# A change to a kernel

A Trainium2 kernel in Tile for eight cores. Each change is traced through the code before it is run; then its result is given, and at the end why.

## The inputs

From the reference program:

~~~python
kernel_name = 'mk_prb_d1_jaxref_r8_0d6f52'
_drawn_inputs = setup_float32
def setup_float32(seed: int=0):
    np.random.seed(seed)
    _w = jnp.asarray
    def _L0_attn_setup():
        import jax, jax.numpy as jnp
        import numpy as np
        DIM_IN, DIM_K, DIM_V, N_QUERY = (128, 128, 128, 8)
        def _kaiming_uniform(key, shape):
            fan_in = shape[-2] if len(shape) > 1 else shape[-1]
            gain = 1.0 / np.sqrt(3.0)
            bound = gain * np.sqrt(3.0 / fan_in)
            return jax.random.uniform(key, shape, jnp.float32, -bound, bound)
        key = jax.random.key(0)
        kx, kq, kk, kv, ko = jax.random.split(key, 5)
        x = jax.random.normal(kx, (4, 256, DIM_IN), dtype=jnp.float32)
        proj_q = _kaiming_uniform(kq, (N_QUERY, DIM_IN, DIM_K))
        proj_k = _kaiming_uniform(kk, (DIM_IN, DIM_K))
        proj_v = _kaiming_uniform(kv, (DIM_IN, DIM_V))
        proj_o = _kaiming_uniform(ko, (N_QUERY, DIM_IN, DIM_V))
        return {'x': x, 'proj_q': proj_q, 'proj_k': proj_k, 'proj_v': proj_v, 'proj_o': proj_o}
    _L0_attn_in = _L0_attn_setup()
    def _L0_ffn_setup():
        import jax, jax.numpy as jnp
        import numpy as np
        A, M, H = (4, 128, 128)
        E, N = (8, 512)
        key = jax.random.key(0)
        kx, k1, k2 = jax.random.split(key, 3)
        x = jax.random.normal(kx, (A, M, H), dtype=jnp.float32)
        w1 = jax.random.normal(k1, (E, H, N), dtype=jnp.float32) * 0.02
        w2 = jax.random.normal(k2, (E, N, H), dtype=jnp.float32) * 0.02
        return {'x': x, 'w1': w1, 'w2': w2}
    _L0_ffn_in = _L0_ffn_setup()
    _d = {'L0_attn_x': _L0_attn_in['x'], 'L0_attn_proj_q': _L0_attn_in['proj_q'], 'L0_attn_proj_k': _L0_attn_in['proj_k'], 'L0_attn_proj_v': _L0_attn_in['proj_v'], 'L0_attn_proj_o': _L0_attn_in['proj_o'], 'L0_ffn_w1': _L0_ffn_in['w1'], 'L0_ffn_w2': _L0_ffn_in['w2']}
    _x0 = _d['L0_attn_x']
    _d['L0_attn_x'] = jax.random.normal(jax.random.fold_in(jax.random.key(0), 1), (8, 1024, 128), dtype=_x0.dtype)
    del _x0
    return _d
def setup_float32(seed=0):
    import zlib
    import numpy as np
    out = dict(_drawn_inputs(seed))
    spreads = {}
    factors = {}
    for name, (base, spread) in spreads.items():
        noise = np.random.default_rng([zlib.crc32(name.encode()), seed]).standard_normal(out[name].shape)
        drawn = base * np.exp(spread * noise) if base else spread * noise
        out[name] = jnp.asarray(drawn.astype(out[name].dtype))
    for name, factor in factors.items():
        out[name] = (out[name] * factor).astype(out[name].dtype)
    return out
def setup_inputs():
    return {k: jnp.asarray(v).astype(jnp.bfloat16) for k, v in setup_float32(0).items()}
~~~

## The kernel

This version passes the check below.

~~~python
from contextlib import ExitStack
import concourse.bass as bass
from concourse import mybir
from concourse.libnrt import PhysicalAddress, get_dma_mask_from_physical, logical_to_physical_core_id
from concourse.masks import make_identity
BF = mybir.dt.bfloat16
F32 = mybir.dt.float32
ACT = mybir.ActivationFunctionType
ALU = mybir.AluOpType
ET = mybir.EngineType
CORES = ("core_a", "core_b", "hbm")
NH = 8
NB = 8
CB = 2
NC = NB // CB
CQ = CB * 128
SHIFT = 50.0
LIMIT = 110.0 ** 2
AX = mybir.AxisListType.X
GROUP = [list(range(8))]
def input_shard_spec():
    return {
        "L0_attn_x": (CORES, None, None),
        "L0_ffn_w1": (CORES, None, None),
        "L0_ffn_w2": (CORES, None, None),
    }
def kernel(tc, ins, outs):
    nc = tc.nc
    x = ins["L0_attn_x"][0].rearrange("(p j) d -> p j d", j=NB)
    wq, wk = ins["L0_attn_proj_q"], ins["L0_attn_proj_k"]
    wv, wo = ins["L0_attn_proj_v"], ins["L0_attn_proj_o"]
    w1, w2 = ins["L0_ffn_w1"][0], ins["L0_ffn_w2"][0]
    out = outs[0][:, :, :].rearrange("r (p j) d -> p r (j d)", j=NB)
    with ExitStack() as ctx:
        const = ctx.enter_context(tc.sbuf_pool(name="const", bufs=1))
        ptp = ctx.enter_context(tc.sbuf_pool(name="ptp", bufs=4))
        small = ctx.enter_context(tc.sbuf_pool(name="small", bufs=4))
        ring = ctx.enter_context(tc.psum_pool(name="ring", bufs=3))
        accp = ctx.enter_context(tc.psum_pool(name="accp", bufs=2))
        def ctile(shape, dt, name):
            return const.tile(shape, dt, name=name)
        xt = ctile([128, NB, 128], BF, "xt")
        wk_t = ctile([128, 128], BF, "wk_t")
        wv_t = ctile([128, 128], BF, "wv_t")
        wo_t = ctile([128, 4, 2, 128], BF, "wo_t")
        wq_t = ctile([128, NH, 128], BF, "wq_t")
        w1_t = ctile([128, 512], BF, "w1_t")
        w2_t = ctile([128, 4, 128], BF, "w2_t")
        wor = wo[:, :, :].rearrange("(a two) d v -> a (two d) v", two=2).rearrange("a (p e) v -> p a e v", e=2)
        wqr = wq[:, :, :].rearrange("h d k -> d h k")
        nc.sync.dma_start(out=xt[:, 0:4], in_=x[:, 0:4])
        nc.scalar.dma_start(out=xt[:, 4:8], in_=x[:, 4:8])
        nc.sync.dma_start(out=wo_t[:], in_=wor)
        nc.scalar.dma_start(out=wv_t[:], in_=wv[:, :])
        nc.scalar.preload_act_table_set("natural_log_exp_and_others")
        nc.sync.dma_start(out=wk_t[:], in_=wk[:, :])
        nc.sync.dma_start(out=wq_t[:, 0:4], in_=wqr[:, 0:4])
        nc.sync.dma_start(out=wq_t[:, 4:8], in_=wqr[:, 4:8])
        nc.sync.dma_start(out=w1_t[:], in_=w1[:, :])
        nc.sync.dma_start(out=w2_t[:], in_=w2[:, :].rearrange("(c n) h -> n c h", n=128))
        warm = ctile([128, 512], BF, "warm")
        nc.vector.memset(warm[:], 0.0)
        eps_t = ctile([128, 1], F32, "eps_t")
        nc.vector.memset(eps_t[:], 1e-5)
        ident = ctile([128, 128], BF, "ident")
        make_identity(nc, ident[:])
        va = ctile([128, NB, NH, 130], BF, "va")
        nc.gpsimd.memset(va[:, :, :, 128:129], 1.0)
        ones = ctile([128, 1], BF, "ones")
        nc.vector.memset(ones[:], 1.0)
        mean_w = ctile([128, 1], BF, "mean_w")
        nc.vector.memset(mean_w[:], 1.0 / 512)
        xn = ctile([128, NB, 128], BF, "xn")
        xnT = ctile([128, NB, 128], BF, "xnT")
        xnTf = xnT[:].rearrange("p j t -> p (j t)")
        kT = ctile([128, NB, 128], BF, "kT")
        qT = ctile([128, NH, 1024], BF, "qT")
        sq = ctile([128, NH, 1024], BF, "sq")
        sqk = ctile([128, 1024], BF, "sqk")
        safe = ctile([128, 4], F32, "safe")
        good = ctile([128, 1], mybir.dt.int32, "good")
        xbar = ctile([128, 1], BF, "xbar")
        nkbar = ctile([128, 1], F32, "nkbar")
        yacc = ctile([128, NB, 128], F32, "yacc")
        yout = ctile([128, NB, 128], BF, "yout")
        every = ctile([128, NC, 8, CQ], BF, "every")
        woT = ctile([128, 1152], BF, "woT")
        bw = ctile([128, NH, 128], BF, "bw")
        ge = ctile([128, 128], BF, "ge")
        gall = ctile([128, 8, 128], BF, "gall")
        g_t = ctile([128, 128], BF, "g_t")
        def slot(dt=F32):
            return ring.tile([128, 1024], dt, name="slot", tag="slot")
        def flat(ap):
            return ap.rearrange("p a b -> p (a b)")
        cc = ctx.enter_context(tc.collective(replica_groups=GROUP, shared_outs=[gall[:], every[:]], sems=1 + NC))
        ctx.enter_context(tc.manual_schedule(engines={ET.PE, ET.Activation, ET.DVE, ET.SP}))
        st = ctile([128, NB, 6], F32, "st")
        mv = ctile([128, NB, 2], F32, "mv")
        lnv = ctile([128, NB], F32, "lnv")
        rstd = ctile([128, NB], F32, "rstd")
        def stats(js):
            for j in js:
                nc.vector.bn_stats(st[:, j], xt[:, j])
        def aggr(js):
            for j in js:
                nc.vector.bn_aggr(mv[:, j], st[:, j])
            sl = slice(js[0], js[-1] + 1)
            nc.scalar.activation(lnv[:, sl], mv[:, sl, 1], ACT.Ln, bias=eps_t[:])
            nc.scalar.activation(rstd[:, sl], lnv[:, sl], ACT.Exp, scale=-0.5)
        def apply(js):
            for j in js:
                nc.vector.tensor_scalar(xn[:, j], xt[:, j], mv[:, j, 0:1], rstd[:, j:j + 1],
                                        ALU.subtract, ALU.mult)
        def transposes(u):
            xps[u] = slot(BF)
            for i in range(4):
                nc.tensor.transpose(xps[u][:, i * 128:(i + 1) * 128], xn[:, 4 * u + i], ident[:])
        def evac_transposes(u):
            nc.vector.tensor_copy(xnTf[:, u * 512:(u + 1) * 512], xps[u][:, 0:512])
        xps = {}
        def evac_to(eng, dst, src):
            if eng == "a":
                nc.scalar.copy(dst, src)
            else:
                nc.vector.tensor_copy(dst, src)
        def wo_transposes(u):
            ps = slot(BF)
            if u == 0:
                nc.tensor.transpose(ps[:, 0:128], wv_t[:], ident[:])
            for i in range(4):
                nc.tensor.transpose(ps[:, 128 + i * 128:256 + i * 128], wo_t[:, 2 * u + i // 2, i % 2], ident[:])
            if u == 0:
                nc.scalar.copy(woT[:, 0:640], ps[:, 0:640])
            else:
                nc.vector.tensor_copy(woT[:, 640:1152], ps[:, 128:640])
        def bw_half(u):
            ps = slot()
            rhs = woT[:, 128 + u * 512:640 + u * 512].rearrange("v (a e p) -> v a p e", a=2, e=2)
            nc.tensor.matmul(ps[:, 0:512], woT[:, 0:128], rhs, start=True, stop=True)
            evac_to("v" if u else "a", flat(bw[:, 4 * u:4 * u + 4]), ps[:, 0:512])
        ps = slot()
        for i in range(7):
            nc.tensor.matmul(ps[:, 0:512], warm[:, 0:128], warm[:], start=True, stop=True)
        stats(range(0, 4))
        aggr(range(0, 4))
        stats(range(4, 8))
        wo_transposes(0)
        apply(range(0, 4))
        transposes(0)
        bw_half(0)
        aggr(range(4, 8))
        evac_transposes(0)
        kps = accp.tile([128, 512], F32, name="acc", tag="acc")
        for j in range(4):
            nc.tensor.matmul(kps[:, 0:1], xn[:, j], mean_w[:], start=(j == 0), stop=(j == 3))
        nc.vector.tensor_copy(xbar[:], kps[:, 0:1])
        nc.tensor.matmul(kps[:, 1:2], wk_t[:], xbar[:], start=True, stop=True)
        nc.vector.tensor_scalar(nkbar[:], kps[:, 1:2], -1.0, None, ALU.mult)
        items = []
        def keys(u):
            ps = accp.tile([128, 512], F32, name="acc", tag="acc")
            nc.tensor.matmul(ps[:], wk_t[:], xnTf[:, u * 512:(u + 1) * 512], start=True, stop=True)
            nc.scalar.activation(flat(kT[:, 4 * u:4 * u + 4]), ps[:], ACT.Identity, bias=nkbar[:])
        def square(eng, dst, src):
            eng.tensor_tensor(dst, src, src, ALU.mult)
        def q_item(c, u, eng, sq_eng=None):
            def fill(ps):
                for i in range(4):
                    nc.tensor.matmul(ps[:, i * CQ:(i + 1) * CQ], wq_t[:, 4 * u + i], xnTf[:, c * CQ:(c + 1) * CQ],
                                     start=True, stop=True)
            def evac(ps):
                q = qT[:, 4 * u:4 * u + 4, c * CQ:(c + 1) * CQ]
                evac_to(eng, q, ps[:].rearrange("p (h q) -> p h q", h=4))
                if sq_eng:
                    square(sq_eng, sq[:, 4 * u:4 * u + 4, c * CQ:(c + 1) * CQ], q)
            items.append((fill, evac, None))
        def v_item(t, u, eng):
            def fill(ps):
                for i in range(2):
                    nc.tensor.matmul(ps[:, i * 512:(i + 1) * 512], xnT[:, 2 * t + i], flat(bw[:, 4 * u:4 * u + 4]),
                                     start=True, stop=True)
            def evac(ps):
                evac_to(eng, va[:, 2 * t:2 * t + 2, 4 * u:4 * u + 4, 0:128],
                        ps[:].rearrange("p (j h d) -> p j h d", j=2, h=4))
            items.append((fill, evac, None))
        def run(item):
            ps = slot()
            item[0](ps)
            item[1](ps)
        nm = ctile([128, 5], BF, "nm")
        nmax = ctile([128, 5], F32, "nmax")
        def norms(ps, col, blocks):
            n = len(blocks)
            for i, b in enumerate(blocks):
                nc.tensor.matmul(ps[:, i:i + 1], b, ones[:], start=True, stop=True)
            nc.vector.reduce_max(nm[:, col:col + 1], ps[:, 0:n], axis=AX)
        def decide(ps, cols):
            n = len(cols)
            for i, c in enumerate(cols):
                nc.tensor.matmul(ps[:, 128 + i * 128:256 + i * 128], nm[:, c:c + 1].to_broadcast([128, 128]), ident[:],
                                 start=True, stop=True)
            nc.vector.reduce_max(nmax[:, cols[0]:cols[-1] + 1],
                                 ps[:, 128:128 + n * 128].rearrange("p (k t) -> p k t", k=n), axis=AX)
            k = cols[-1] - 1
            nc.vector.tensor_scalar(safe[:, k:k + 1], nmax[:, k + 1:k + 2], nmax[:, 0:1], LIMIT, ALU.mult, ALU.is_le)
        def q_squares(h0, h1, c):
            return [sq[:, h, q * 128:(q + 1) * 128] for h in range(h0, h1) for q in range(c * CB, (c + 1) * CB)]
        def bound_items(k, blocks):
            items.append((lambda ps: norms(ps, k + 1, blocks), lambda ps: None, None))
            items.append((lambda ps: decide(ps, [k + 1]), lambda ps: None, None))
        accs = {}
        def s_item(h, c, s):
            state = {}
            def fill(ps):
                for i in range(4):
                    nc.tensor.matmul(ps[:, i * CQ:(i + 1) * CQ], kT[:, s * 4 + i], qT[:, h, c * CQ:(c + 1) * CQ],
                                     start=True, stop=True)
            def evac(ps):
                state["pt"] = pt = ptp.tile([128, 4, CQ], BF, name="pt", tag="pt")
                nc.scalar.activation(flat(pt[:]), ps[:], ACT.Exp, bias=-SHIFT, scale=safe[:, c + h // 4:c + h // 4 + 1] if c == 0 else (safe[:, 2:3] if c == 1 else 1.0))
            def post():
                pt = state["pt"]
                if s == 0:
                    accs[h, c] = accp.tile([128, 512], F32, name="acc", tag="acc")
                acc = accs[h, c]
                for i in range(4):
                    kb = s * 4 + i
                    for qb in range(CB):
                        nc.tensor.matmul(acc[:, qb * 129:(qb + 1) * 129], pt[:, i, qb * 128:(qb + 1) * 128],
                                         va[:, kb, h, 0:129], start=(kb == 0 and qb == 0),
                                         stop=(kb == NB - 1 and qb == CB - 1), skip_group_check=True)
                if s == 1:
                    finish(h, c)
            items.append((fill, evac, post))
        def ffn_fill(ps):
            for j in range(NB):
                nc.tensor.matmul(ps[:, j * 128:(j + 1) * 128], xnT[:, j], g_t[:], start=True, stop=True)
        def ffn_item():
            def evac(ps):
                nc.vector.tensor_tensor(flat(yacc[:, 0:CB]), ps[:, 0:CQ], flat(yacc[:, 0:CB]), ALU.add)
                nc.vector.tensor_tensor(flat(yacc[:, CB:NB]), ps[:, CQ:1024], flat(xt[:, CB:NB]), ALU.add)
            items.append((ffn_fill, evac, None))
        def slow_path():
            ps = slot()
            ffn_fill(ps)
            nc.vector.tensor_tensor(flat(yacc[:]), ps[:], flat(xt[:]), ALU.add)
            m = ctile([128, 1], F32, "slow_m")
            r = ctile([128, 1], F32, "slow_r")
            pb = ctile([128, NB, 128], BF, "slow_p")
            pT = ctile([128, NB, 128], BF, "slow_pT")
            vh = ctile([128, NB, 130], BF, "slow_v")
            qh = ctile([128, 1024], BF, "slow_q")
            with tc.For_i(0, NH) as h:
                nc.vector.tensor_copy(vh[:], va[:, :, bass.ds(h, 1), :].rearrange("p k o d -> p k (o d)"))
                nc.vector.tensor_copy(qh[:], qT[:, bass.ds(h, 1), :].rearrange("p o q -> p (o q)"))
                for b in range(NB):
                    ps = slot()
                    for u in range(2):
                        nc.tensor.matmul(ps[:, u * 512:(u + 1) * 512], qh[:, b * 128:(b + 1) * 128],
                                         flat(kT[:, 4 * u:4 * u + 4]), start=True, stop=True)
                    nc.vector.reduce_max(m[:], ps[:], axis=AX, negate=True)
                    nc.scalar.activation(flat(pb[:]), ps[:], ACT.Exp, bias=m[:])
                    pp = slot(BF)
                    for kb in range(NB):
                        nc.tensor.transpose(pp[:, kb * 128:(kb + 1) * 128], pb[:, kb], ident[:])
                    nc.vector.tensor_copy(flat(pT[:]), pp[:])
                    acc = accp.tile([128, 512], F32, name="acc", tag="acc")
                    for kb in range(NB):
                        nc.tensor.matmul(acc[:, 0:129], pT[:, kb], vh[:, kb, 0:129],
                                         start=(kb == 0), stop=(kb == NB - 1))
                    nc.vector.reciprocal(r[:], acc[:, 128:129])
                    nc.vector.scalar_tensor_tensor(yacc[:, b], acc[:, 0:128], r[:], yacc[:, b], ALU.mult, ALU.add)
            nc.vector.tensor_copy(yout[:, 0:CB], yacc[:, 0:CB])
            nc.vector.memset(kT[:], 0.0)
            nc.vector.memset(va[:, :, :, 0:128], 0.0)
        def finish(h, c):
            acc = accs.pop((h, c))
            rl = small.tile([128, CB], F32, name="rl", tag="rl")
            a = acc[:, 0:CB * 129].rearrange("p (j d) -> p j d", j=CB)
            nc.vector.reciprocal(rl[:], a[:, :, 128])
            for i in range(CB):
                b = c * CB + i
                prev = xt[:, b] if c == 0 and h == 0 else yacc[:, b]
                nc.vector.scalar_tensor_tensor(yout[:, b] if h == NH - 1 else yacc[:, b],
                                               a[:, i, 0:128], rl[:, i:i + 1], prev, ALU.mult, ALU.add)
            if h == NH - 1 and c > 0:
                if c == 1:
                    gather(0)
                gather(c)
        def ffn_weights():
            w1T = ctile([128, 4, 128], BF, "w1T")
            ps = slot(BF)
            for c in range(4):
                nc.tensor.transpose(ps[:, c * 128:(c + 1) * 128], w1_t[:, c * 128:(c + 1) * 128], ident[:])
            nc.vector.tensor_copy(flat(w1T[:]), ps[:, 0:512])
            def second():
                ps = slot()
                for c in range(4):
                    nc.tensor.matmul(ps[:, 0:128], w1T[:, c], w2_t[:, c], start=(c == 0), stop=(c == 3))
                nc.vector.tensor_copy(ge[:], ps[:, 0:128])
                inc = cc.remote_dma_broadcast_einops(gall[:], ge[:], remote_sem=cc.sems[0], repeat="R p f -> S p R f")
                cc.wait_inc(cc.sems[0], inc, acquire=[gall[:]])
            def third():
                gs = ctile([128, 4, 128], F32, "gs")
                nc.vector.tensor_tensor(gs[:], gall[:, 0:4], gall[:, 4:8], ALU.add)
                nc.vector.tensor_tensor(gs[:, 0:2], gs[:, 0:2], gs[:, 2:4], ALU.add)
                nc.vector.tensor_tensor(g_t[:], gs[:, 0], gs[:, 1], ALU.add)
            second.third = third
            return second
        def gather(c):
            mine = flat(yout[:, c * CB:(c + 1) * CB])
            cols = slice(c * CQ, (c + 1) * CQ)
            nc.sync.dma_start(out=out[:, 0, cols], in_=mine)
            for arm in tc.SwitchCoreId([ET.Pool, ET.SP], n=256):
                rank = arm.logical % 8
                phys = [logical_to_physical_core_id(arm.logical - rank + r, arm.node_id_4) for r in range(8)]
                root = [p for p in range(128) if physical(p, arm.node_id_4) == arm.logical - rank][0]
                masks = {}
                for r in range(1, 8):
                    p = [p for p in range(128) if physical(p, arm.node_id_4) == arm.logical - rank + r][0]
                    masks[r] = get_dma_mask_from_physical(p, root)
                if rank == 0:
                    total = sum(bin(m).count("1") for m in masks.values())
                    cc.wait_inc(cc.sems[1 + c], total, acquire=[every[:, c]])
                    nc.sync.dma_start(out=out[:, 1:8, cols], in_=every[:, c, 1:8])
                else:
                    pa = PhysicalAddress.from_phys(root, node_id=arm.node_id_4)
                    cc.remote_dma(every[:, c, rank], mine, remote_sem=cc.sems[1 + c],
                                  pid=pa.pnc, routing_id=pa.rid, dma_engine_mask=masks[rank])
        def physical(p, node):
            from concourse.libnrt import physical_to_logical_core_id
            return physical_to_logical_core_id(p, node)
        keys(0)
        apply(range(4, 8))
        q_item(0, 0, "a")
        run(items.pop())
        v_item(0, 0, "a")
        first_v = items.pop()
        vps = slot()
        first_v[0](vps)
        transposes(1)
        evac_transposes(1)
        keys(1)
        square(nc.vector, sq[:, 0:4, 0:CQ], qT[:, 0:4, 0:CQ])
        square(nc.vector, sqk[:], flat(kT[:]))
        first_v[1](vps)
        v_item(1, 0, "a")
        run(items.pop())
        bps = accp.tile([128, 512], F32, name="acc", tag="acc")
        norms(bps, 1, q_squares(0, 4, 0))
        norms(bps, 0, [sqk[:, i * 128:(i + 1) * 128] for i in range(8)])
        wo_transposes(1)
        decide(bps, [0, 1])
        bw_half(1)
        s_item(0, 0, 0)
        v_item(2, 0, "v")
        v_item(3, 0, "v")
        s_item(0, 0, 1)
        q_item(0, 1, "a", nc.vector)
        s_item(1, 0, 0)
        s_item(1, 0, 1)
        v_item(0, 1, "v")
        s_item(2, 0, 0)
        v_item(1, 1, "a")
        s_item(2, 0, 1)
        bound_items(1, q_squares(4, 8, 0))
        v_item(2, 1, "v")
        s_item(3, 0, 0)
        v_item(3, 1, "v")
        s_item(3, 0, 1)
        s_item(4, 0, 0)
        q_item(1, 0, "v", nc.gpsimd)
        s_item(4, 0, 1)
        s_item(5, 0, 0)
        q_item(1, 1, "v", nc.gpsimd)
        s_item(5, 0, 1)
        s_item(6, 0, 0)
        s_item(6, 0, 1)
        ffn_item()
        s_item(7, 0, 0)
        bound_items(2, q_squares(0, 8, 1))
        s_item(7, 0, 1)
        for h in range(NH):
            s_item(h, 1, 0)
            if h < 4:
                q_item(2 + h // 2, h % 2, "v", nc.gpsimd)
            s_item(h, 1, 1)
            if h == 6:
                bound_items(3, q_squares(0, 8, 2) + q_squares(0, 8, 3))
        check_at = len(items) - 1
        for c in range(2, NC):
            for h in range(NH):
                s_item(h, c, 0)
                s_item(h, c, 1)
        D = 2
        n = len(items)
        for i in range(n + D):
            if i < n:
                fill, evac, _ = items[i]
                ps = slot()
                fill(ps)
                evac(ps)
            if i == check_at:
                nc.vector.tensor_reduce(safe[:, 3:4], safe[:], axis=AX, op=ALU.min)
                nc.vector.tensor_copy(good[:], safe[:, 3:4])
                ok = nc.values_load(good[0:1, 0:1], min_val=0, max_val=1)
                with tc.If(ok == 0, preferred_fallthrough_block=False):
                    slow_path()
            if i >= D and items[i - D][2]:
                items[i - D][2]()
            if i == 10:
                second = ffn_weights()
            if i == 12:
                second()
            if i == 24:
                second.third()
~~~

## The check

Each version is built for the chip and then run in the instruction-level simulator with its race detector on. The run must end, and the outputs must be finite and agree with the reference within bounds. A version can fail by a data race, a semaphore race, a deadlock, NaN or inf, wrong values, a read of memory that it has not written, or a refusal by the build. The simulator fills memory that was never written with NaN and refuses most reads of bytes that still belong to an earlier tile. Tile gives a tile its slot at its first write; tiles of one tag take their slots in the order in which the code first writes them, while other ready work may be reordered; a deadlock over slots is found when the kernel is built. The race detector takes semaphore waits and drains, with what follows from them, as order. Queue order serves between TensorE's matmuls and transposes, except in the row-tile case below; on another engine it does not order a compute instruction's write after an earlier compute instruction's read, whatever the distance. It also counts as data races, when nothing orders them, two engines on one PSUM bank and 32-partition quadrant, reads included; two matmuls from different row tiles of one tiling mode into one bank and quadrant; and two Pool instructions in which different Q7 cores both read or both write the same 16 partitions, the cores being counted from each operand's start partition. A wait on an engine's compute instruction covers its earlier compute instructions. Most reads of SBUF or PSUM bytes last written under another tensor's name are refused, padding included.

## Change 1, to the kernel above

~~~diff
--- before.py
+++ after.py
@@ -148,8 +148,8 @@
         wo_transposes(0)
         apply(range(0, 4))
         transposes(0)
+        aggr(range(4, 8))
         bw_half(0)
-        aggr(range(4, 8))
         evac_transposes(0)
         kps = accp.tile([128, 512], F32, name="acc", tag="acc")
         for j in range(4):
@@ -175,14 +175,14 @@
                 if sq_eng:
                     square(sq_eng, sq[:, 4 * u:4 * u + 4, c * CQ:(c + 1) * CQ], q)
             items.append((fill, evac, None))
-        def v_item(t, u, eng):
+        def v_item(g, t, eng):
             def fill(ps):
-                for i in range(2):
-                    nc.tensor.matmul(ps[:, i * 512:(i + 1) * 512], xnT[:, 2 * t + i], flat(bw[:, 4 * u:4 * u + 4]),
+                for i in range(4):
+                    nc.tensor.matmul(ps[:, i * 256:(i + 1) * 256], xnT[:, 4 * t + i], flat(bw[:, 2 * g:2 * g + 2]),
                                      start=True, stop=True)
             def evac(ps):
-                evac_to(eng, va[:, 2 * t:2 * t + 2, 4 * u:4 * u + 4, 0:128],
-                        ps[:].rearrange("p (j h d) -> p j h d", j=2, h=4))
+                evac_to(eng, va[:, 4 * t:4 * t + 4, 2 * g:2 * g + 2, 0:128],
+                        ps[:].rearrange("p (j h d) -> p j h d", j=4, h=2))
             items.append((fill, evac, None))
         def run(item):
             ps = slot()
@@ -190,25 +190,27 @@
             item[1](ps)
         nm = ctile([128, 5], BF, "nm")
         nmax = ctile([128, 5], F32, "nmax")
-        def norms(ps, col, blocks):
+        def norms(ps, col, blocks, at=0, start=True):
             n = len(blocks)
             for i, b in enumerate(blocks):
-                nc.tensor.matmul(ps[:, i:i + 1], b, ones[:], start=True, stop=True)
-            nc.vector.reduce_max(nm[:, col:col + 1], ps[:, 0:n], axis=AX)
-        def decide(ps, cols):
+                nc.tensor.matmul(ps[:, at + i:at + i + 1], b, ones[:], start=start, stop=True, skip_group_check=not start)
+            nc.vector.reduce_max(nm[:, col:col + 1], ps[:, at:at + n], axis=AX)
+        def decide(ps, cols, at=0, start=True):
             n = len(cols)
             for i, c in enumerate(cols):
-                nc.tensor.matmul(ps[:, 128 + i * 128:256 + i * 128], nm[:, c:c + 1].to_broadcast([128, 128]), ident[:],
-                                 start=True, stop=True)
+                nc.tensor.matmul(ps[:, at + i * 128:at + 128 + i * 128], nm[:, c:c + 1].to_broadcast([128, 128]),
+                                 ident[:], start=start, stop=True, skip_group_check=not start)
             nc.vector.reduce_max(nmax[:, cols[0]:cols[-1] + 1],
-                                 ps[:, 128:128 + n * 128].rearrange("p (k t) -> p k t", k=n), axis=AX)
+                                 ps[:, at:at + n * 128].rearrange("p (k t) -> p k t", k=n), axis=AX)
             k = cols[-1] - 1
             nc.vector.tensor_scalar(safe[:, k:k + 1], nmax[:, k + 1:k + 2], nmax[:, 0:1], LIMIT, ALU.mult, ALU.is_le)
         def q_squares(h0, h1, c):
             return [sq[:, h, q * 128:(q + 1) * 128] for h in range(h0, h1) for q in range(c * CB, (c + 1) * CB)]
-        def bound_items(k, blocks):
-            items.append((lambda ps: norms(ps, k + 1, blocks), lambda ps: None, None))
-            items.append((lambda ps: decide(ps, [k + 1]), lambda ps: None, None))
+        SPARE = CB * 129
+        hooks = {}
+        def bound_hooks(k, blocks, at, then):
+            hooks[at] = lambda acc: norms(acc, k + 1, blocks, SPARE, False)
+            hooks[then] = lambda acc: decide(acc, [k + 1], SPARE, False)
         accs = {}
         def s_item(h, c, s):
             state = {}
@@ -230,6 +232,8 @@
                         nc.tensor.matmul(acc[:, qb * 129:(qb + 1) * 129], pt[:, i, qb * 128:(qb + 1) * 128],
                                          va[:, kb, h, 0:129], start=(kb == 0 and qb == 0),
                                          stop=(kb == NB - 1 and qb == CB - 1), skip_group_check=True)
+                if (h, c, s) in hooks:
+                    hooks[h, c, s](acc)
                 if s == 1:
                     finish(h, c)
             items.append((fill, evac, post))
@@ -252,7 +256,7 @@
             vh = ctile([128, NB, 130], BF, "slow_v")
             qh = ctile([128, 1024], BF, "slow_q")
             with tc.For_i(0, NH) as h:
-                nc.vector.tensor_copy(vh[:], va[:, :, bass.ds(h, 1), :].rearrange("p k o d -> p k (o d)"))
+                nc.vector.tensor_copy(vh[:, :, 0:129], va[:, :, bass.ds(h, 1), 0:129].rearrange("p k o d -> p k (o d)"))
                 nc.vector.tensor_copy(qh[:], qT[:, bass.ds(h, 1), :].rearrange("p o q -> p (o q)"))
                 for b in range(NB):
                     ps = slot()
@@ -331,8 +335,8 @@
         def physical(p, node):
             from concourse.libnrt import physical_to_logical_core_id
             return physical_to_logical_core_id(p, node)
+        apply(range(4, 8))
         keys(0)
-        apply(range(4, 8))
         q_item(0, 0, "a")
         run(items.pop())
         v_item(0, 0, "a")
@@ -341,53 +345,50 @@
         first_v[0](vps)
         transposes(1)
         evac_transposes(1)
+        square(nc.vector, sqk[:, 0:512], flat(kT[:, 0:4]))
         keys(1)
         square(nc.vector, sq[:, 0:4, 0:CQ], qT[:, 0:4, 0:CQ])
-        square(nc.vector, sqk[:], flat(kT[:]))
-        first_v[1](vps)
-        v_item(1, 0, "a")
-        run(items.pop())
+        square(nc.vector, sqk[:, 512:1024], flat(kT[:, 4:8]))
         bps = accp.tile([128, 512], F32, name="acc", tag="acc")
         norms(bps, 1, q_squares(0, 4, 0))
-        norms(bps, 0, [sqk[:, i * 128:(i + 1) * 128] for i in range(8)])
-        wo_transposes(1)
-        decide(bps, [0, 1])
-        bw_half(1)
+        norms(bps, 0, [sqk[:, i * 128:(i + 1) * 128] for i in range(8)], 64)
+        decide(bps, [0, 1], 128)
+        first_v[1](vps)
         s_item(0, 0, 0)
+        v_item(0, 1, "v")
+        s_item(0, 0, 1)
+        s_item(1, 0, 0)
+        q_item(0, 1, "a", nc.vector)
+        s_item(1, 0, 1)
+        v_item(1, 0, "v")
+        s_item(2, 0, 0)
+        v_item(1, 1, "v")
+        s_item(2, 0, 1)
+        bound_hooks(1, q_squares(4, 8, 0), (2, 0, 0), (3, 0, 0))
+        s_item(3, 0, 0)
         v_item(2, 0, "v")
-        v_item(3, 0, "v")
-        s_item(0, 0, 1)
-        q_item(0, 1, "a", nc.vector)
-        s_item(1, 0, 0)
-        s_item(1, 0, 1)
-        v_item(0, 1, "v")
-        s_item(2, 0, 0)
-        v_item(1, 1, "a")
-        s_item(2, 0, 1)
-        bound_items(1, q_squares(4, 8, 0))
+        s_item(3, 0, 1)
         v_item(2, 1, "v")
-        s_item(3, 0, 0)
-        v_item(3, 1, "v")
-        s_item(3, 0, 1)
         s_item(4, 0, 0)
         q_item(1, 0, "v", nc.gpsimd)
         s_item(4, 0, 1)
+        v_item(3, 0, "v")
         s_item(5, 0, 0)
-        q_item(1, 1, "v", nc.gpsimd)
+        v_item(3, 1, "v")
         s_item(5, 0, 1)
+        q_item(1, 1, "a", nc.gpsimd)
         s_item(6, 0, 0)
         s_item(6, 0, 1)
+        bound_hooks(2, q_squares(0, 8, 1), (6, 0, 0), (7, 0, 0))
+        s_item(7, 0, 0)
         ffn_item()
-        s_item(7, 0, 0)
-        bound_items(2, q_squares(0, 8, 1))
         s_item(7, 0, 1)
         for h in range(NH):
             s_item(h, 1, 0)
             if h < 4:
                 q_item(2 + h // 2, h % 2, "v", nc.gpsimd)
             s_item(h, 1, 1)
-            if h == 6:
-                bound_items(3, q_squares(0, 8, 2) + q_squares(0, 8, 3))
+        bound_hooks(3, q_squares(0, 8, 2) + q_squares(0, 8, 3), (5, 1, 0), (6, 1, 0))
         check_at = len(items) - 1
         for c in range(2, NC):
             for h in range(NH):
@@ -401,14 +402,19 @@
                 ps = slot()
                 fill(ps)
                 evac(ps)
+            if i >= D and items[i - D][2]:
+                items[i - D][2]()
             if i == check_at:
-                nc.vector.tensor_reduce(safe[:, 3:4], safe[:], axis=AX, op=ALU.min)
-                nc.vector.tensor_copy(good[:], safe[:, 3:4])
                 ok = nc.values_load(good[0:1, 0:1], min_val=0, max_val=1)
                 with tc.If(ok == 0, preferred_fallthrough_block=False):
                     slow_path()
-            if i >= D and items[i - D][2]:
-                items[i - D][2]()
+            if i == check_at - 1:
+                nc.vector.tensor_reduce(safe[:, 3:4], safe[:], axis=AX, op=ALU.min)
+                nc.vector.tensor_copy(good[:], safe[:, 3:4])
+            if i == 3:
+                wo_transposes(1)
+            if i == 5:
+                bw_half(1)
             if i == 10:
                 second = ffn_weights()
             if i == 12:
~~~

### Trace

1. Hunks in order.
 - `aggr(range(4, 8))` moves ahead of `bw_half(0)`.
 - `v_item(g, t, eng)`: head pair g, key blocks 4t..4t+3, ring slot in four 256-column pieces.
 - `norms` and `decide` gain `at` and `start`; `bound_items` becomes `bound_hooks`, working in acc columns from `SPARE = CB * 129` = 258.
 - `post` calls hooks before `finish`.
 - The slow path copies 129 of `va`'s 130 columns into `vh`.
 - `apply` goes before `keys(0)`; `sqk` is squared in halves; `bps` uses columns 0, 64 and 128; `first_v[1]` comes later.
 - The item list is reordered.
 - In the loop, the post precedes the check, the reduction runs at `check_at - 1`, and `wo_transposes(1)` and `bw_half(1)` run at i = 3 and 5.

2. `aggr` move. DVE runs `bn_aggr` on `st[:, 4..7]`, already written by `stats(range(4, 8))`; ACT runs Ln and Exp into columns 4..7. `apply(range(4, 8))` still follows both. `xps[0]` holds a ring slot across `bw_half(0)`, whose tile takes the third slot (warm, wo, xps0, bw: warm is done). Closed.

3. `v_item` indices. For g=0, t=0: i=0 writes columns 0:256 from `xnT[:, 0]` and i=3 writes 768:1024 from `xnT[:, 3]`; no piece crosses the 512-column bank edge. Two pieces share a bank, each start=True and complete; the second start clears bits, not data, as the Trainium skill's PSUM page states. Evacuation `(j h d)` with j=4, h=2 fits `va[:, 0:4, 0:2, 0:128]`. The first fill reads `xnT` blocks 0..3 only, written by `evac_transposes(0)`, and `bw[:, 0:2]` from `bw_half(0)`. Closed.

4. New item indices: 0 s(0,0,0), 1 v(0,1), 2 s(0,0,1), 3 s(1,0,0), 4 q(0,1), 5 s(1,0,1), 6 v(1,0), 7 s(2,0,0), 8 v(1,1), 9 s(2,0,1), 10 s(3,0,0), 11 v(2,0), 12 s(3,0,1), 13 v(2,1), 14 s(4,0,0), 15 q(1,0), 16 s(4,0,1), 17 v(3,0), 18 s(5,0,0), 19 v(3,1), 20 s(5,0,1), 21 q(1,1), 22 s(6,0,0), 23 s(6,0,1), 24 s(7,0,0), 25 ffn, 26 s(7,0,1). The c=1 items run 27..46, so `check_at` = 46.

5. Does any post read `va` before its v item? A post runs two trips later. s(0,0,0) posts at 2 with `first_v`; s(0,0,1) at 4 needs v(0,1) at 1; s(2,0,0) at 9 needs v(1,0) at 6; s(2,0,1) at 11 needs item 8; s(4,0,0) at 16 needs item 11; s(4,0,1) at 18 needs 13; s(6,0,0) at 24 needs 17; s(6,0,1) at 25 needs 19. Items with g=2 read `bw[:, 4:6]`, made at i=5 from `woT[:, 640:1152]`, made at i=3; the earliest is item 11. Column 128 of `va` comes from the Pool memset. All ordered by data.

6. Does the fill of ffn at 25 see `g_t`? `second.third()` is emitted at the end of i=24, one trip earlier. Its evacuation updates `yacc[:, 0:2]`, begun by finish(0,0) at i=4, and writes `yacc[:, 2:8]`, first read by finish(0,1) at 31. finish(7,0) at 28 reads the sum. Closed, with one trip to spare.

7. Hooks and `safe`. Bound 1: norms after s(2,0,0), i=9, on `sq` heads 4..7 written in item 4; decide after s(3,0,0), i=12, writes `safe[:, 1]`; s(4,0,0) reads it at 14. Bound 2: norms at 24 reads `sq` c=1 from items 15 and 21 (Pool squares, SBUF only); decide at 26 writes `safe[:, 2]`; s(0,1,0) reads it at 27. Bound 3: s(5,1,0) is item 41, norms at 43, `sq` c=2 and 3 from items 28, 31, 34 and 37; decide at 45 for item 43 writes `safe[:, 3]`. The reduction at i=45 stands after the post in the loop, so it sees all four columns. `values_load` at 46 follows `good`.

8. Do hook matmuls damage the open sums? acc is 512 F32, one bank; the sums fill 0..257. Norms fill 258..265, 258..273 or 258..289; decide fills 258..385. The group's only start=True is kb=0, qb=0, which clears the whole bank's bits; hooks run after it with start=False, so the spare columns have clear bits and are overwritten. Every norms and decide pair uses different accs: (2,0) and (3,0), (6,0) and (7,0), (5,1) and (6,1), so no spare column is written twice within one clear. The s=1 matmuls add only in 0..257, whose bits remain set. `reduce_max` reads exactly the columns written. Could DVE's read meet PE's s=1 writes in the bank? It is one tile, and Tile serialises two engines on the same bank of one tensor. The hook matmuls carry `skip_group_check=True`, as the sums do. Closed.

9. `bps`: norms columns 0..7 and 64..71, decide 128..383, every one start=True and complete before the next reads. nm columns 1 and 0 are both written before `decide(bps, [0, 1], 128)`. The first half of `sqk` follows `keys(0)`, the second `keys(1)`; `kT` halves match. The accp order kps, keys 0, keys 1, bps, acc never needs a third live tile.

10. Ring slots: vps spans `transposes(1)` to `first_v[1]`; xps1 uses another and is evacuated earlier on DVE. The `vps` copy on ACT waits for nothing later. Then each item is evacuated before the next slot is asked for; the tiles at i=3 and 5 likewise. No wait points forward in program order on the manually ordered engines.

11. Check position. At i=46 the post of 44 = s(6,1,1) has run `finish(6, 1)`, so no acc is live inside the If, and only the pt tiles of items 45 and 46 remain. If taken, zeroed `va` makes the h=7 posts add zero while column 128 stays 1, and `slow_path` rewrites `yacc` and `yout[:, 0:CB]` before `gather(0)` at 48. Consistent.

12. Slow-path copy: `va[:, :, bass.ds(h, 1), 0:129].rearrange("p k o d -> p k (o d)")`. o has size 1 and step 130 against 129 d elements; does the merge hold? With one element in o no step is taken, so the pattern is 129 unit steps. Whether the builder compares steps on a size-1 dim is not shown in these lines. `vh` columns 0:129 are exactly those read by the matmul.

13. Weighing: every moved read has its writer ahead, every spare column has clear bits, no slot cycle appears. The riskiest new access is the start=False norms write into an open acc bank, closed by the s=0 group's `start=(kb == 0 and qb == 0)` running first in the same post. What remains is the size-1 merge of step 12, on which no fault is shown. The forecast is a pass.

Verdict before the run: it passes the check (chance of passing: 80 in 100).

### Result

The version passed the check.

## Why change 1 passed

A near version deadlocked:

~~~text
concourse.bass_interp.DeadlockException: Deadlock detected!
Tile acc_1067 (needed by I-1021, BassTileConditionalBlock from kernel.py::407) is waiting for a slot of tag 'acc' (without tag= or offset=, a tile's tag is its name) of pool 'accp' (bufs=2); only 1 of that tag's slots is held (by acc_986), but this control-flow block can't start until as many are free as its body uses.
If the tiles on a line above must be live at the same time, raise bufs= for their tag or give some of them another tag.
Core 0, ins I-1263, InstMatmult from kernel.py::232 deadlocked waiting for instruction I-1262, InstMemset from kernel.py::280 to complete in instruction I-1263
[cut]
~~~

From that version to this one:

~~~diff
--- before.py
+++ after.py
@@ -403,10 +403,10 @@
                 fill(ps)
                 evac(ps)
+            if i >= D and items[i - D][2]:
+                items[i - D][2]()
             if i == check_at:
                 ok = nc.values_load(good[0:1, 0:1], min_val=0, max_val=1)
                 with tc.If(ok == 0, preferred_fallthrough_block=False):
                     slow_path()
-            if i >= D and items[i - D][2]:
-                items[i - D][2]()
             if i == check_at - 1:
                 nc.vector.tensor_reduce(safe[:, 3:4], safe[:], axis=AX, op=ALU.min)
~~~

The easiest place to break was the conditional at `i == check_at`. Its body `slow_path()` takes `acc` tiles in a loop. The message gives the rule: the block cannot start until as many slots of that tag are free as its body uses, and `accp` has `bufs=2`.

With the new item list, `check_at` is 46 and item 44 is s(6,1,1). Its accumulator is first written by the post of item 43, at i=45, and released only after `finish(6, 1)` in the post of item 44, at i=46. The passing version runs `items[i - D][2]()` before the `if i == check_at:` block, so no accumulator is open there.

The near version ran that post after the block. `acc_986` is the one for (6,1), the only accumulator open there, and it held a slot that only the later matmuls and `finish(6, 1)` could release. One of those matmuls, I-1263, waits for I-1262, the memset of `va` inside the body, and the body waits for the slot.

In the parent the check also stood before the post. There the two items of `bound_items(3, ...)` separated s(6,1,1) from s(7,1,0), so `finish(6, 1)` had run two trips before the check and the post at `check_at` was `None`. This change removed those items.

On a chip. No chip run of this version is shown, and a pass in the simulator leaves that open.

The trace in hindsight. The forecast was right. Step 11 decided it: `finish(6, 1)` precedes the If, so "no acc is live inside the If". It did not state the slot demand of the block, and step 13 ranked the hook matmuls as the greater risk.

Step 2 is false at "whose tile takes the third slot": of warm, wo, xps0 and bw, xps0 is the third tile and bw the fourth, which needs the first slot back from warm. Its conclusion stands.

The item indices, bank columns and trips of steps 4 to 9 recount correctly. The "one trip to spare" of step 6 is only the step from the end of i=24 to the fill at i=25: one trip later, `second.third()` would come after that fill. The pass settles the doubt of step 12: the builder accepted the merge over the size-1 dimension.

To carry over. When items are removed from a software-pipelined list, or a conditional is moved in its loop, count which pool tiles are still open at the conditional: those that its body does not use and that are released only by work after it must leave as many slots of their tag as its body uses.
